# A change to a kernel

A Trainium2 kernel in raw Bass. Each change is traced through the code before it is run; then its result is given, and at the end why.

## The inputs

From the reference program:

~~~python
kernel_name = 'mk_conv_attn_hybrid_d2_conv_nhwc1024_r4_ac42e3'
~~~

The reference program's inputs, by name, type and shape:

~~~text
x: float32 [16, 16, 16, 256]
L0_conv_t: float32 [16]
L0_conv_weights1: float32 [16, 16, 16, 2]
L0_conv_ke_weights: float32 [4, 8, 32]
L0_conv_ke_bias: float32 [1, 1, 32]
L1_attn_W_q: float32 [256, 256]
L1_attn_W_k: float32 [256, 256]
L1_attn_W_v: float32 [256, 256]
L1_attn_W_o: float32 [256, 256]
L1_ffn_router_w: float32 [256, 8]
L1_ffn_w_fc: float32 [8, 256, 1024]
L1_ffn_w_proj: float32 [8, 1024, 256]
~~~

## The kernel

This version passes the check below. Parts that the changes do not touch are left out, as marked.

~~~python
from contextlib import ExitStack
import numpy as np
import concourse.bass as bass
from concourse import mybir
F32 = mybir.dt.float32
BF16 = mybir.dt.bfloat16
F32R = mybir.dt.float32r
I32 = mybir.dt.int32
ALU = mybir.AluOpType
ACT = mybir.ActivationFunctionType
AX_X = mybir.AxisListType.X
P = 128
B, HT, WI, D = 16, 16, 16, 256
TOK = B * HT * WI
SEQ = HT * WI
NT = TOK // P
DH = D // P
# ... lines 18 to 22 left out
CB = B // CHUNKS
CT = CB * DH
GN_EPS, LN_EPS = 1e-5, 1e-5
E, DFF = 8, 1024
FC = DFF // P
PICKS = 2
BATCHES = (0, 4), (4, 4), (8, 4), (12, 4)
# ... lines 30 to 32 left out
RIDE = 2 * E
VW = D + RIDE
WHERE = 3 * P
# ... lines 36 to 42 left out
ROW_W, ROW_ID = D, D + E
ROW = D + E + 1
REGION = TOK + GS
LATE = 3
RESIDENT = E - LATE
# ... lines 48 to 51 left out
assert (EARLY * SEQ * PICKS * RESIDENT // E - RESIDENT * (GS - 1) + GS - 1) // GS >= AHEAD
# ... lines 53 to 58 left out
TWO_PI = 2.0 * np.pi
PI_LOW = 3.1415925
def two_pi_parts():
    parts, rest = [], TWO_PI
    for _ in range(3):
        step = 2.0 ** (np.floor(np.log2(rest)) - 8)
        parts.append(float(np.floor(rest / step) * step))
        rest -= parts[-1]
    return parts + [float(np.float32(rest))]
# ... lines 68 to 70 left out
def split(a, parts):
    ends = np.cumsum(parts)
    return [a[:, int(end - n):int(end)] for end, n in zip(ends, parts)]
def constants():
# ... lines 75 to 99 left out
    return {
        "dft": dft.astype(f), "masks": masks.astype(f), "group": np.concatenate([np.kron(np.eye(P // 8), np.full((8, 8), 1 / n)) for n in (16, 8 * SEQ)], axis=1).astype(f),
# ... lines 102 to 104 left out
def hybrid_block(nc, x_tok_d, x_ch_d, time_in_d, conv_in_d, w_in_d, attn_in_d, w_ffn_d, c_ident_d, c_idft_d, c_fill_d,
                 c_ids_d, c_numbers_d, out_d, slots_d):
    with ExitStack() as ctx:
# ... lines 108 to 110 left out
        def place(area, name, shape, dt=F32):
            at = filled.setdefault(area, AREAS[area][0])
            size = -(-int(np.prod(shape[1:])) * 4 // 32) * 32
            assert at + size <= AREAS[area][1], (area, name)
            filled[area] = at + size
            return nc.alloc_sbuf_tensor_at(name, shape, dt, offset=start + at)
        EXPERT = (DH * DFF + FC * D) * 4
# ... lines 118 to 123 stand in the diff
            "always": (0, ALWAYS_BYTES),
            "softmax": (ALWAYS_BYTES, ALWAYS_BYTES + Z_BYTES),
            "h_low": (ALWAYS_BYTES, ALWAYS_BYTES + Z_BYTES),
            "ffn": (ALWAYS_BYTES + Z_BYTES, weights_at),
            "weights": (weights_at, end),
# ... lines 129 to 135 stand in the diff
        def tl(name, shape, dt=F32):
            return place("tail", name, shape, dt)
        def cv(name, shape, dt=F32):
            return place("conv", name, shape, dt)
        def ff(name, shape, dt=F32):
            return place("ffn", name, shape, dt)
        def ps(name):
            return ctx.enter_context(nc.psum_tensor(name, [P, 512], F32))
        def sem(name):
            return ctx.enter_context(nc.semaphore(name))
        ident = place("always", "ident", [P, P])
        slot_w = place("always", "slot_w", [P, GROUPS, 2])
        slot_id = place("always", "slot_id", [P, GROUPS, 2], I32)
        table = place("always", "table", [P, 4, GROUPS], I32)
        order = place("always", "order", [P, E], I32)
        add_id = place("always", "add_id", [P, 2], I32)
        warm = place("always", "warm", [P, 1])
# ... lines 153 to 185 left out
        zr = at("zr", [P, NG, B, HT])
        zi = at("zi", [P, NG, B, HT])
        at("between", [P, 24])
        x = at("x", [P, NT, D])
        power = tl("power", [P, 6])
        attn_in = tl("attn_in", [P, sum(ATTN_PARTS)])
        ident_in, causal, counting, experts, router = split(attn_in[:, :], ATTN_PARTS)
        counting = counting.rearrange("p (n q) -> p n q", n=2)
        ranks, regions = experts[:, 0:E], experts[:, E:2 * E]
        router = router.rearrange("p (h e) -> p h e", h=DH)
# ... lines 196 to 202 stand in the diff
        g_t = tl("g_t", [P, DH, SEQ])
        v_b = [place(area, f"v_b{n}", [P, 2, VW]) for n, area in enumerate(("tail", "attention"))]
        causal_16 = at("causal_16", [P, P], BF16)
        ident_16 = at("ident_16", [P, P], BF16)
        ids = at("ids", [P, NT], I32)
        fill = place("sent", "fill", [P, 2, ROW])
        rows = place("sent", "rows", [P, NT, ROW])
# ... lines 210 to 215 left out
        p_b = place("softmax", "p_b", [P, 3 * P])
        p_t = place("softmax", "p_t", [P, 3 * P])
# ... lines 218 to 232 left out
        before = tl("before", [P, E * BT])
# ... lines 234 to 237 left out
        slot = place("always", "slot", [P, PICKS, NT], I32)
        tail_f = tl("tail_f", [P, E])
        tail = place("always", "tail", [P, E], I32)
        numbers = place("always", "numbers", [P, FULL, E])
# ... lines 242 to 249 left out
        counts = place("always", "counts", [P, 5, E])
        expert_at = place("always", "expert_at", [P, E])
        region_at = place("always", "region_at", [P, E])
        steps_at = place("always", "steps_at", [P, 2, E])
        expert_step = steps_at[:, 1]
        done = place("always", "done", [P, E])
        offset = place("always", "offset", [P, 3, E + 1])
        half_units = place("always", "half_units", [P, 4, E])
        half_past = place("always", "half_past", [P, 3, HALVES, E])
        half_plan = place("always", "half_plan", [P, 5, HALVES])
        w_ffn = place("weights", "w_ffn", [P, E, DH * DFF + FC * D])
        h_low = [place("h_low", "h_lo0", [P, FC // 2, GS], F32R)]
# ... lines 262 to 272 left out
        psT1, psT2, psG, psV, psS, psP, psO, psI = banks = [ps(n) for n in (
            "psT1", "psT2", "psG", "psV", "psS", "psP", "psO", "psI")]
        ld_emb, ld_qkvo, ld_conv, ld_attn, ld_ident, ld_idft = (
            sem(n) for n in ("ld_emb", "ld_qkvo", "ld_conv", "ld_attn", "ld_ident", "ld_idft"))
        ld_x = [sem("ld_x_first"), sem("ld_x_rest")]
        ld_xc = [sem(f"ld_xc{c}") for c in range(CHUNKS)]
        emb_step, emb_ready, sin_ready, temb_mm, temb_step, temb_ready = (
            sem(n) for n in ("emb_step", "emb_ready", "sin_ready", "temb_mm", "temb_step", "temb_ready"))
        mix_built, wabs_step, wabs_ready, norm_mm, inv_step, inv_ready = (
            sem(n) for n in ("mix_built", "wabs_step", "wabs_ready", "norm_mm", "inv_step", "inv_ready"))
        qkvo_mm, qkvo_ready = sem("qkvo_mm"), sem("qkvo_ready")
        gn_raw, gn_stats, gn_mm, gn_sq, gn_var, gn_sd, gn_inv, gn_rs, gn_done, gn_done_dve = (
            sem(n) for n in ("gn_raw", "gn_stats", "gn_mm", "gn_sq", "gn_var", "gn_sd", "gn_inv", "gn_rs", "gn_done", "gn_done_dve"))
        dft_mm, z_ready, mix_mm, spec_ready = (sem(n) for n in ("dft_mm", "z_ready", "mix_mm", "spec_ready"))
        idft_step, idft_ready = sem("idft_step"), sem("idft_ready")
        spec_upper, idft_mm, x1_ready, xn_ready = (
            sem(n) for n in ("spec_upper", "idft_mm", "x1_ready", "xn_ready"))
        colsum_mm, route_w, vot_mm, vot_ready, ride_mm, ride_ready = (
# ... lines 291 to 296 stand in the diff
            sem(n) for n in ("mask_ready", "nmax_ready", "probs_ready", "pt_mm", "pt_ready", "pv_mm", "rinv_ready"))
        x2_ready, xn2_ready, ride_read, logits_ready, gap_scaled = (
            sem(n) for n in ("x2_ready", "xn2_ready", "ride_read", "logits_ready", "gap_scaled"))
        power_ready = sem("power_ready")
        ld_route, ld_numbers, ids_ready, pick_step, ones_ready = (
            sem(n) for n in ("ld_route", "ld_numbers", "ids_ready", "pick_step", "ones_ready"))
        pool_passed, dve_passed, sp_passed, act_passed = (
            sem(n) for n in ("pool_passed", "dve_passed", "sp_passed", "act_passed"))
        top_step, gap_ready, ratio_ready, weights_ready, before_ready = (
            sem(n) for n in ("top_step", "gap_ready", "ratio_ready", "weights_ready", "before_ready"))
        where_mm, where_read, slot_step, slot_ready = (
            sem(n) for n in ("where_mm", "where_read", "slot_step", "slot_ready"))
        stored_first, stored_next, stored_late, stored_last = (sem(n) for n in ("stored_first", "stored_next", "stored_late", "stored_last"))
        scattered_early, scattered_ending = sem("scattered_early"), sem("scattered_ending")
        spec_lower = sem("spec_lower")
        wabs_summed, exp_loaded = sem("wabs_summed"), sem("exp_loaded")
        known_added, known_mm, known_read, known_step, order_ready, first_step, first_ready, sorted_ready, located, row_ready = (
            sem(n) for n in ("known_added", "known_mm", "known_read", "known_step", "order_ready", "first_step", "first_ready", "sorted_ready", "located", "row_ready"))
        carry_ready = sem("carry_ready")
        half_step, halves_ready = sem("half_step"), sem("halves_ready")
        counts_mm, plan_step, plan_ready, filled_up, idle_stored = (
            sem(n) for n in ("counts_mm", "plan_step", "plan_ready", "filled_up", "idle_stored"))
        ld_w = sem("ld_w")
        xg_loaded, xg_t_mm, x_hi_ready, x_lo_ready, meta_read, up_mm, gelu_done, h_hi_ready, h_ready = (
            sem(n) for n in ("xg_loaded", "xg_t_mm", "x_hi_ready", "x_lo_ready", "meta_read", "up_mm", "gelu_done", "h_hi_ready", "h_ready"))
        fc_hi_ready, fc_lo_ready, pj_hi_ready, down_mm, y_ready, id_ready, y_added = (
            sem(n) for n in ("fc_hi_ready", "fc_lo_ready", "pj_hi_ready", "down_mm", "y_ready", "id_ready", "y_added"))
        pj_lo_ready = [sem(f"pj_lo_ready{a}") for a in range(2)]
        def gn_tile(c, n):
            at = (c * CB + n // DH) * SEQ
            return xc[:, n % DH, at:at + SEQ]
        def mix_bank(half, og):
            return (psS, psP, psO, (psI, psT1)[half])[og]
# ... lines 330 to 334 left out
        def on(b):
            return not isinstance(b, int) or 0 <= b < B
        def later(b):
            return not isinstance(b, int) or b > 0
        def weights_in(eng, n):
# ... lines 340 to 342 left out
            eng.dma_start(w_ffn[:, (n + LATE) % E, :],
# ... lines 344 to 368 left out
        def batch_at(last_and):
            return [j for j, (b, n) in enumerate(BATCHES) if b + n - 1 == last_and]
        def batch_of(b):
            return max(j for j, (first, n) in enumerate(BATCHES) if first <= b)
        def tiles_in(j):
            return 2 * BATCHES[j][1]
        def norms_in(k):
            return (0 if on(k - 2) else 2), (4 if on(k + 2) else 2)
        def counts_in(j):
            bank, at = (psI, 0) if j == len(BATCHES) - 1 else (psP, WHERE)
            return bank[:, at:at + E * tiles_in(j)]
# ... lines 380 to 387 left out
        def hidden_in(g, c):
            return (psG, psV, psT2, psT1)[c][:, :].rearrange("p (f n) -> p f n", f=2)[:, :, 0:parts_of(g) * P]
# ... lines 390 to 407 left out
        def _(sp):
# ... lines 409 to 418 left out
            for n, at in enumerate((slice(0, NT // 4), slice(NT // 4, NT))):
                sp.dma_start(x[:, at, :], x_tok_d.rearrange("(n p) d -> p n d", p=P)[:, at, :]).then_inc(ld_x[n], 16)
# ... lines 421 to 430 left out
            def store(b, landed):
                sp.wait_ge(x2_ready, b * 2 + 2)
                sp.dma_start(out_d[bass.ds(b * SEQ, SEQ)].rearrange("(s p) d -> p s d", p=P),
# ... lines 434 to 442 left out
            def gather(g):
                if g:
                    sp.wait_ge(xg_t_mm, g)
                    sp.wait_ge(meta_read, 2 * g)
                load_group(sp, g)
# ... lines 448 to 451 left out
            gather(0)
# ... lines 453 to 455 left out
            gather(1)
            gathered(1)
            weights_in(sp, 2)
            store(B - 1, stored_last)
            gather(2)
            gathered(2)
            weights_in(sp, 3)
# ... lines 463 to 474 stand in the diff
            sp.wait_ge(idle_stored, 16)
            gather(AHEAD)
            gathered(AHEAD)
            sp.wait_ge(xn2_ready, 2 * B)
            sp.wait_ge(pv_mm, B)
            for n in range(RESIDENT, E):
                weights_in(sp, n)
            sp.wait_ge(y_added, added_before(GROUPS))
        @block.gpsimd
        def _(pool):
# ... lines 485 to 510 left out
            nc.gpsimd.tensor_tensor(idft_parts[MC:2 * MC, :], idft[:, :], idft_parts[0:MC, :].bitcast(F32),
                                    ALU.subtract).then_inc(idft_ready, 1)
# ... lines 513 to 515 left out
            def root(k):
                first, end = norms_in(k)
                end += 2 if end == 4 else 0
                pool.wait_ge(var_ready, k + 3)
                nc.gpsimd.tensor_tensor(roots[:, k + 2, first:end], ve[:, first:end], power[:, first:end],
# ... lines 521 to 531 left out
            def pool_slot(k):
                if on(k - 2) or on(k + 2):
# ... lines 534 to 547 left out
            def add(g):
                n = parts_of(g)
                if later(g):
# ... lines 551 to 561 left out
            def proj_lower(g, halves=range(2)):
                planned(pool, g)
                e = pool.value_load(table[0:1, 0, bass.ds(g, 1)], min_val=0, max_val=E - 1)
                for a in halves:
                    pool.wait_ge(pj_hi_ready, g * 2 + a + 1)
                    nc.gpsimd.tensor_tensor(
                        pj_lo[:, 4 * a:4 * a + 4, :],
                        w_ffn[:, bass.ds(e, 1), (2 + a) * DFF:(3 + a) * DFF].rearrange("p a (c d) -> p (a c) d", d=D),
                        pj_hi[:, 4 * a:4 * a + 4, :].bitcast(F32), ALU.subtract).then_inc(pj_lo_ready[a], 1)
# ... lines 571 to 591 left out
        def _(act):
# ... lines 593 to 615 left out
            normalised(2, range(5, CT))
            normalised(3, range(CT - GN_BY_DVE))
            act.wait_ge(temb_ready, 1)
            nc.scalar.activation(tpow[:, :], tabs[:, :], ACT.Exp, scale=-1.0).then_inc(exp_loaded, 1)
            def copy(out, src, done, **kw):
                nc.scalar.activation(out, src, ACT.Copy, **kw).then_inc(done, 1)
            def normed_in(b):
# ... lines 623 to 628 stand in the diff
                copy(g_t[:, :, :], psG[:, :], gt_ready, scale=float(D) ** -0.5)
            def probs_out(b):
                act.wait_ge(pt_mm, b + 1)
                if later(b):
                    act.wait_ge(pv_mm, b)
                copy(p_t[:, :], psP[:, 0:3 * P], pt_ready)
            def values(b):
                act.wait_ge(v_mm, b + 1)
# ... lines 637 to 639 left out
                for s, bank in enumerate((psV, psT2)):
                    copy(v_b[b % 2][:, s, :], bank[:, 0:VW], v_ready)
            def pick_ratio(j):
                act.wait_ge(gap_scaled, j + 1)
                if later(j):
# ... lines 645 to 647 left out
            def softmax(b):
                act.wait_ge(nmax_ready, b + 1)
                if later(b):
# ... lines 651 to 656 left out
            def upper_spec(p):
                if p > 1:
                    act.wait_ge(idft_mm, 2 * p - 2)
                this = spec[:, p * 2 * SEQ:(p + 1) * 2 * SEQ]
                copy(spec_parts[0:MC, p % 2, :], this, spec_upper)
                copy(spec_parts[MC:2 * MC, p % 2, :], this, spec_upper)
# ... lines 663 to 668 left out
            def first_table():
                act.wait_ge(located, 1)
                copy(table[:, 0, 0:AHEAD], first_at[:, :], first_ready, bias=float(LATE))
                copy(table[:, 2, 0:AHEAD], first_at[:, :], first_ready, scale=16.0, bias=16.0)
# ... lines 673 to 679 left out
            def act_slot(k):
                if k == B:
                    x_upper(0)
                if on(k - 1):
# ... lines 684 to 689 left out
                    for j in batch_at(k - 4):
                        pick_ratio(j)
                if on(k):
                    keys_in(k)
                if on(k + 1):
                    if later(k + 1):
                        act.wait_ge(t1_mm, k + 1)
# ... lines 697 to 702 stand in the diff
                    proj_upper(0, 0)
                    for j in batch_at(k - 4):
                        pick_ratio(j)
                    gelu(0, 0)
                    act.wait_ge(stored_next, 16 * (EARLY + 5 - STORED_FIRST))
                    cast(0, 0)
                if on(k):
                    values(k)
                if on(k + 1):
                    normed_in(k + 1)
                if on(k - 3) and k < B:
# ... lines 714 to 716 left out
                if k % 2 == 0 and on(k + 4):
                    upper_spec(k // 2 + 2)
                if k == EARLY + 4:
                    act.wait_ge(sorted_ready, 1)
                    copy(order[:, :], expert_at[:, :], order_ready)
                    copy(region_at[:, :], expert_at[:, :], order_ready, scale=float(REGION))
# ... lines 723 to 733 left out
            def fc_upper(g, par, parts=range(DH), known=None):
# ... lines 735 to 738 left out
                for a in parts:
                    copy(fc_hi[par][:, a, :], w_ffn[:, bass.ds(e, 1), a * DFF:(a + 1) * DFF].rearrange("p a f -> p (a f)"),
                         fc_hi_ready)
            def proj_upper(g, a):
                e = expert_of(g)
                if later(g):
                    act.wait_ge(down_mm, g * 2 + a - 1)
                copy(pj_hi[:, 4 * a:4 * a + 4, :],
                     w_ffn[:, bass.ds(e, 1), (2 + a) * DFF:(3 + a) * DFF].rearrange("p a (c d) -> p (a c) d", d=D),
                     pj_hi_ready)
            def x_upper(g):
                act.wait_ge(xg_t_mm, g + 1)
                if later(g):
                    act.wait_ge(up_mm, g * 4)
                n = parts_of(g) * P
                copy(x_hi[:, :, 0:n], rows_bank(g)[:, :].rearrange("p (h n) -> p h n", h=DH)[:, :, 0:n], x_hi_ready)
# ... lines 755 to 758 left out
            def outputs(g):
                act.wait_ge(down_mm, g * 2 + 2)
                if later(g):
                    act.wait_ge(y_added, added_before(g))
                n = parts_of(g)
                for s, bank in enumerate((psP, psO)[:n]):
                    nc.scalar.activation(y[:, s, :], bank[:, 0:D], ACT.Copy,
                                         scale=slot_w[:, bass.ds(g, 1), s]).then_inc(y_ready, 2 // n)
            def cast(g, c):
                act.wait_ge(gelu_done, g * 4 + c + 1)
                copy(h_hi[:, 2 * c:2 * c + 2, :], hidden_in(g, c), h_hi_ready)
# ... lines 770 to 776 left out
            def act_group(g, par):
# ... lines 778 to 816 left out
                        outputs(g - 1)
                    gelu(g, 2)
                    gelu(g, 3)
                if g_on(g + 1) and not relieved(g):
                    x_upper(g + 1)
                if g_on(g + 2) and not (isinstance(g, int) and g + 2 <= AHEAD):
                    load_planned(g + 2)
                if g_on(g + 1):
# ... lines 825 to 831 stand in the diff
            copy(g_t[:, :, :], psT2[:, :], vot_ready)
            act.wait_ge(ride_mm, 1)
            nc.scalar.activation(vo_w[:, :, D:D + E], psT1[:, 0:DH * E].rearrange("p (h e) -> p h e", h=DH),
                                 ACT.Copy).then_inc(ride_ready, 1)
            run_attention(act, act_slot)
            run_groups(act, act_group)
            outputs(GROUPS - 1)
        @block.vector
        def _(dve):
            steps = [0]
            def link(ins):
                steps[0] += 1
# ... lines 844 to 849 stand in the diff
            dve.wait_ge(ld_emb, 16)
            a, turns, near = ang[:, 0, :], ang[:, 1, :], ang[:, 2, :]
            link(v.tensor_scalar(a, t_row[:, :], angles[:, 0:1], None, ALU.mult))
            link(v.tensor_scalar(turns, a, 1 / TWO_PI, MAGIC, ALU.mult, ALU.add))
            link(v.tensor_scalar(turns, turns, MAGIC, None, ALU.subtract))
            for turn in two_pi_parts():
                link(v.scalar_tensor_tensor(a, turns, -turn, a, ALU.mult, ALU.add))
            link(v.tensor_scalar(a, a, PI_LOW, -PI_LOW, ALU.min, ALU.max))
# ... lines 858 to 869 left out
            def time_weights():
                dve.wait_ge(temb_mm, 1)
                for c in range(2):
                    v.tensor_scalar(temb[:, c, :], psT1[:, c * HT:(c + 1) * HT], bias[:, c:c + 1], None,
# ... lines 874 to 888 left out
            def gn_variance(c):
                dve.wait_ge(gn_mm, c + 1)
                bank = gn_bank(c)
                v.tensor_copy(gmu[:, c, :], bank[:, CT:2 * CT]).then_inc(gn_sq, 1)
                dve.wait_ge(gn_sq, 2 * c + 1)
                v.tensor_tensor(gsq[:, c, :], bank[:, CT:2 * CT], gmu[:, c, :], ALU.mult).then_inc(gn_sq, 1)
                dve.wait_ge(gn_sq, 2 * c + 2)
                v.scalar_tensor_tensor(gvar[:, c, :], bank[:, 0:CT], GN_EPS, gsq[:, c, :], ALU.add,
                                       ALU.subtract).then_inc(gn_var, 1)
# ... lines 898 to 954 left out
            def sums_inverse(b):
                dve.wait_ge(probs_ready, b * 2 + 2)
                if later(b):
                    dve.wait_ge(logits_ready, b)
                v.reciprocal(rinv[:, :], rsum[:, :]).then_inc(rinv_ready, 1)
            def attn_out(b):
# ... lines 961 to 963 left out
                for s in range(2):
                    v.scalar_tensor_tensor(x_in[:, s, :], (psO, psT1)[s][:, 0:D], rinv[:, s:s + 1], x_in[:, s, :],
# ... lines 966 to 971 left out
            def variances(k):
                first, end = norms_in(k)
                dve.wait_ge(stats_ready, sum(on(n - 2) + on(n + 2) for n in range(-2, k + 1)))
                for n in range(first, end):
# ... lines 976 to 978 left out
                ins = v.tensor_scalar(ve[:, first:end], mv[:, first:end, 1], LN_EPS, None, ALU.add)
                if end == 4:
                    ins = v.tensor_scalar(ve[:, 4:6], mv[:, 2:4, 1], LN_EPS, None, ALU.add)
                ins.then_inc(var_ready, 1)
            def shifts(k):
                first, end = norms_in(k)
                dve.wait_ge(roots_ready, k + 3)
                v.scalar_tensor_tensor(shift[:, k + 2, first:end], mv[:, first:end, 0], -1.0, roots[:, k + 2, first:end],
                                       ALU.mult, ALU.mult).then_inc(shift_ready, 1)
            def normalise(b, k):
                alone(xn2_ready, 2 * b)
# ... lines 990 to 994 left out
            def highest(b):
                dve.wait_ge(s_mm, b + 1)
                if later(b):
# ... lines 998 to 1002 left out
            def ride_in(b):
                dve.wait_ge(v_ready, 2 * b + 2)
                v.tensor_tensor(ride[:, :, :], v_b[b % 2][:, :, D + E:VW], wide(roots[:, b, 4:6]), ALU.mult).then_inc(ride_read, 1)
            def logits_in(b):
                dve.wait_ge(ride_read, b + 1)
                at = 2 * (b - BATCHES[batch_of(b)][0])
                for s, bank in enumerate((psO, psT1)):
                    ins = v.scalar_tensor_tensor(logits[:, at + s, :], bank[:, D:D + E], rinv[:, s:s + 1], ride[:, s, :],
                                                 ALU.mult, ALU.add)
                ins.then_inc(logits_ready, 1)
            def pick(j, n):
# ... lines 1014 to 1033 left out
                if n == 1:
                    if later(j):
                        dve.wait_ge(ratio_ready, j)
                    v.tensor_tensor(gap[:, every], best[:, 1, every], best[:, 0, every], ALU.subtract).then_inc(gap_ready, 1)
# ... lines 1038 to 1043 left out
            def count_picks(j):
# ... lines 1045 to 1047 left out
                done = [3 * j]
                def then(ins):
                    done[0] += 1
                    ins.then_inc(before_ready, 1)
                    dve.wait_ge(before_ready, done[0])
                if later(j):
# ... lines 1054 to 1060 left out
                done[0] += 1
                dve.wait_ge(before_ready, done[0])
# ... lines 1063 to 1131 left out
            def order_counts():
# ... lines 1133 to 1135 left out
                known_then(v.tensor_tensor(expert_step[:, 0:E - 1], expert_at[:, 1:E], expert_at[:, 0:E - 1], ALU.subtract))
# ... lines 1137 to 1143 left out
            def first_ones():
                v.memset(done[:, :], 0.0).then_inc(first_step, 1)
# ... lines 1146 to 1148 left out
            def first_counts():
                first_then(v.tensor_scalar(first_groups, known_key[:, 0:RESIDENT], 1.0 / GS, (0.5 - GS / 2) / GS, ALU.mult, ALU.add))
                first_then(v.tensor_scalar(first_groups, first_groups, MAGIC, None, ALU.add))
                first_then(v.tensor_scalar(first_groups, first_groups, MAGIC, None, ALU.subtract))
# ... lines 1153 to 1157 left out
            def first_rows():
                some, n = slice(0, RESIDENT - 1), RESIDENT
                jump = steps_at[:, 0, some]
                first_then(v.tensor_copy(done[:, 0:1], first_ends[:, 0:1]))
                first_then(v.tensor_tensor(done[:, 1:n], first_ends[:, 1:n], first_ends[:, 0:n - 1], ALU.subtract))
                first_then(v.tensor_scalar(jump, expert_step[:, some], float(REGION), None, ALU.mult))
                first_then(v.scalar_tensor_tensor(jump, done[:, some], -float(GS), jump, ALU.mult, ALU.add))
                first_then(v.tensor_tensor(first_sum[:, :, :, some], first_past[:, :, some].unsqueeze(1).broadcast_to([P, 2, AHEAD, n - 1]),
                                           steps_at[:, :, some].unsqueeze(2).broadcast_to([P, 2, AHEAD, n - 1]), ALU.mult))
                first_then(v.tensor_reduce(first_plan[:, :, :], first_sum[:, :, :, some], AX_X, ALU.add))
                v.scalar_tensor_tensor(first_plan[:, 0, :], first_numbers, float(GS), first_plan[:, 0, :],
                                       ALU.mult, ALU.add).then_inc(row_ready, 1)
            def lower_spec(p):
                dve.wait_ge(spec_upper, 2 * p + 2)
                if p > 1:
                    dve.wait_ge(idft_mm, 2 * p - 2)
# ... lines 1174 to 1179 stand in the diff
                        alone(known_mm, 1)
                    where_in(j)
                    if j == KNOWN:
                        known_in()
                if on(k - 3) or on(k + 1):
                    shifts(k - 1)
                if on(k - 2):
                    alone(x2_ready, 2 * k - 2)
                    statistics(k - 2, 0)
                if not on(k + 2) and on(k - 2):
# ... lines 1190 to 1202 left out
                if k == B - 1:
                    alone(spec_upper, B)
                    fc_lower(0, 0, expert_of(0), range(0, 1))
                if on(k - 1):
# ... lines 1207 to 1216 left out
                if on(k + 2):
                    conv_out(k + 2)
                    alone(x1_ready, k + 3)
                    statistics(k + 2, 2)
                if on(k + 2):
# ... lines 1222 to 1228 left out
                    spec_of(1, 3)
                if on(k - 1):
                    attn_out(k - 1)
                if k == EARLY + 4:
                    first_counts()
                if k == B - 1:
                    fc_lower(0, 0, expert_of(0), range(1, DH))
# ... lines 1236 to 1241 stand in the diff
                    logits_in(k - 1)
                if k % 2 == 0 and on(k + 4):
                    lower_spec(k // 2 + 2)
                if k == EARLY + 2:
                    first_ones()
                if k == EARLY + 5:
                    first_rows()
# ... lines 1249 to 1257 left out
            n_slots, n_groups, ends, ones, whole = (counts[:, n] for n in range(5))
# ... lines 1259 to 1269 left out
            def plan_groups():
# ... lines 1271 to 1276 left out
                step(v.tensor_scalar(n_groups, n_groups, MAGIC, None, ALU.subtract))
            def plan_ends():
                step(v.tensor_tensor(n_groups, n_groups, done[:, :], ALU.subtract))
                step(v.tensor_tensor_scan(whole, ones, n_groups, 0.0, ALU.mult, ALU.add))
                step(v.tensor_scalar(ends, whole, float(REST), None, ALU.min))
                step(v.scalar_tensor_tensor(jump, done[:, :], float(GS), region_at[:, :], ALU.mult, ALU.add))
                step(v.tensor_scalar(off[:, 0:1], jump[:, 0:1], -1.0, None, ALU.mult))
                step(v.scalar_tensor_tensor(off[:, 1:E], ends[:, 0:E - 1], float(GS), jump[:, 1:E], ALU.mult, ALU.subtract))
                step(v.memset(off[:, E:E + 1], -BIG))
                step(v.tensor_tensor(jump, off[:, 1:E + 1], off[:, 0:E], ALU.subtract))
# ... lines 1287 to 1293 left out
            def plan_row_table():
                step(v.scalar_tensor_tensor(plan[:, 0, :], numbers[:, 0:REST, 0], float(GS), plan[:, 0, :], ALU.mult, ALU.subtract))
                step(v.tensor_scalar(plan[:, 0, :], plan[:, 0, :], off[:, 0:1], None, ALU.subtract))
# ... lines 1297 to 1307 left out
            def plan_weight_table():
                step(v.tensor_scalar(plan[:, 3, :], plan[:, 2, :], float(RESIDENT), float(-E), ALU.is_ge, ALU.mult))
                step(v.scalar_tensor_tensor(plan[:, 3, :], plan[:, 2, :], float(LATE), plan[:, 3, :], ALU.add, ALU.add))
# ... lines 1311 to 1322 left out
            def half_counts():
                half(v.tensor_scalar(units, n_slots, 1.0 / UNIT, 63.5 / UNIT, ALU.mult, ALU.add))
                half(v.tensor_scalar(units, units, MAGIC, None, ALU.add))
                half(v.tensor_scalar(units, units, MAGIC, None, ALU.subtract))
                half(v.tensor_copy(twice[:, 0:1], ends[:, 0:1]))
                half(v.tensor_tensor(twice[:, 1:E], ends[:, 1:E], ends[:, 0:E - 1], ALU.subtract))
                half(v.tensor_tensor(twice, twice, done[:, :], ALU.add))
                half(v.tensor_scalar(twice, twice, 2.0, None, ALU.mult))
                half(v.tensor_tensor(left, units, twice, ALU.subtract))
                half(v.tensor_scalar(left, left, 0.0, None, ALU.max))
            def half_ends_in():
                half(v.tensor_tensor_scan(half_ends, ones, left, 0.0, ALU.mult, ALU.add))
                half(v.tensor_tensor(left, left, half_ends, ALU.subtract))
# ... lines 1336 to 1342 left out
                half(v.tensor_tensor(next_h, next_h, past_h, ALU.subtract))
# ... lines 1344 to 1349 left out
            def half_weights():
                half(v.tensor_tensor(base_h, next_h, expert_at[:, :].unsqueeze(1).broadcast_to([P, HALVES, E]), ALU.mult))
                half(v.tensor_reduce(expert, base_h, AX_X, ALU.add))
                half(v.tensor_copy(table[:, 3, FULL:GROUPS], expert))
                half(v.tensor_reduce(position, past_h, AX_X, ALU.add))
                half(v.tensor_scalar(position, position, float(E - 1), None, ALU.min))
                half(v.tensor_scalar(weights_of, position, float(RESIDENT), float(-E), ALU.is_ge, ALU.mult))
                half(v.scalar_tensor_tensor(weights_of, position, float(LATE), weights_of, ALU.add, ALU.add))
                half(v.tensor_copy(table[:, 0, FULL:GROUPS], weights_of))
                half(v.tensor_scalar(landed, position, 16.0, 16.0, ALU.mult, ALU.add))
# ... lines 1360 to 1367 stand in the diff
                    lower(fc_lo[par][:, a, :], w_ffn[:, bass.ds(e, 1), a * DFF:(a + 1) * DFF].rearrange("p a f -> p (a f)"),
                          fc_hi[par][:, a, :], fc_lo_ready)
            def x_lower(g):
                dve.wait_ge(x_hi_ready, g + 1)
                n = parts_of(g) * P
                lower(x_lo[:, :, 0:n], rows_bank(g)[:, :].rearrange("p (h n) -> p h n", h=DH)[:, :, 0:n], x_hi[:, :, 0:n], x_lo_ready)
            def hidden(g, c):
                dve.wait_ge(gelu_done, g * 4 + c + 1)
# ... lines 1376 to 1379 left out
                lower(h_low[c // 2][:, c % 2 * 2:c % 2 * 2 + 2, 0:n], h, h_hi[:, 2 * c:2 * c + 2, 0:n], h_ready)
            def proj_lower(g, halves):
                e = expert_of(g)
                for a in halves:
                    dve.wait_ge(pj_hi_ready, g * 2 + a + 1)
                    lower(pj_lo[:, 4 * a:4 * a + 4, :],
                          w_ffn[:, bass.ds(e, 1), (2 + a) * DFF:(3 + a) * DFF].rearrange("p a (c d) -> p (a c) d", d=D),
                          pj_hi[:, 4 * a:4 * a + 4, :], pj_lo_ready[a])
            def slot_meta(g):
                at = dve.value_load(table[0:1, 3, bass.ds(g, 1)], min_val=0, max_val=E - 1) + ROW_W
                n = parts_of(g)
                alone(xg_loaded, g * 16 + 16)
                v.tensor_copy(slot_w[:, bass.ds(g, 1), 0:n].rearrange("p a s -> p s a"), xg[:, 0:n, bass.ds(at, 1)]).then_inc(meta_read, 1)
                v.tensor_copy(slot_id[:, bass.ds(g, 1), 0:n].rearrange("p a s -> p s a"),
                              xg[:, 0:n, ROW_ID:ROW_ID + 1].bitcast(I32)).then_inc(meta_read, 1)
            def between(g, c):
# ... lines 1396 to 1409 left out
                if g == 0 and c == 1:
                    pick(last, 0)
                    alone(stored_late, 32)
                    alone(xn2_ready, 2 * B - 2)
                if g == 1 and c == 1:
                    alone(counts_mm, 1)
# ... lines 1416 to 1470 left out
                    hidden(g, 1)
                    slot_meta(g + 1)
                    hidden(g, 2)
                    hidden(g, 3)
                    x_lower(g + 1)
            dve.wait_ge(spec_ready, WI)
            lower_spec(0)
# ... lines 1478 to 1483 stand in the diff
            statistics(B - 1, 0)
            variances(B + 1)
            run_groups(dve, dve_group)
        @block.tensor
        def _(pe):
            mm = nc.tensor.matmul
            pe.wait_ge(ld_emb, 16)
            pe.wait_ge(sin_ready, 1)
            mm(psT1[:, 0:HT], temb_rw[:, :], emb[:, :], start=True, stop=True)
            mm(psT1[:, HT:2 * HT], temb_iw[:, :], emb[:, :], start=True, stop=True).then_inc(temb_mm, 1)
            pe.wait_ge(ld_conv, 16)
            def group_means(c):
# ... lines 1496 to 1498 left out
                bank = gn_bank(c)
                for n in range(2):
                    mm(bank[:, 0:2 * CT], group[:, 0, :], gst[:, c, :, 3 * n:3 * n + 2].rearrange("p n k -> p k n"),
                       start=(n == 0), stop=False)
                mm(bank[:, 0:CT], group[:, 1, :], gst[:, c, :, 2], start=False, stop=False)
                mm(bank[:, 0:CT], group[:, 1, :], gst[:, c, :, 5], start=False, stop=True).then_inc(gn_mm, 1)
            def fold(w, m, bank):
                for a in range(DH):
                    for e in range(DH):
                        ins = mm(bank[:, a * D:(a + 1) * D], w[:, e, a * P:(a + 1) * P], m[:, e, :],
                                 start=(e == 0), stop=(e == DH - 1))
                ins.then_inc(qkvo_mm, 1)
            def spectra(half, groups=range(NG)):
                cols = slice(half * SEQ // 2, (half + 1) * SEQ // 2)
                for g in groups:
                    for j in range(4):
                        for hh in range(DH):
                            ins = mm(banks[g][32 * j:32 * j + 32, cols], dft[:, hh, :],
                                     xc[:, hh, :].rearrange("p (n i) -> p i n", i=WI)[:, 4 * g + j, cols],
                                     start=(hh == 0), stop=(hh == DH - 1))
# ... lines 1519 to 1524 left out
            for og in range(NG):
                ins = mm(psI[:, og * HT:(og + 1) * HT],
# ... lines 1527 to 1540 left out
            def mix_of(half, og):
                if half:
                    pe.wait_ge(spec_ready, min(4 * og + 4, 12))
                if half and og == NG - 1:
                    pe.wait_ge(ride_ready, 1)
                for g in range(NG):
                    for n, (w, z) in enumerate(((mix_r, zr), (mix_i, zi))):
                        if og == 0:
                            pe.wait_ge(z_ready, 2 * g + n + 1)
                        ins = mm(mix_bank(half, og)[:, 0:B // 2 * HT],
# ... lines 1551 to 1559 left out
            def idft_of(b):
# ... lines 1561 to 1563 left out
                if later(b):
                    pe.wait_ge(x1_ready, b)
                at = b % 2 * SEQ
                for s in range(2):
                    ins = mm(psI[:, s * D:(s + 1) * D], spec_parts[:, p % 2, at + s * P:at + (s + 1) * P], idft_parts[:, :],
                             start=True, stop=True)
                ins.then_inc(idft_mm, 1)
            def transposes(b):
# ... lines 1572 to 1577 stand in the diff
                                                  xn[:, s, hh * P:(hh + 1) * P], ident[:, :])
# ... lines 1579 to 1597 stand in the diff
                pe.wait_ge(before_ready, 3 * j + 3)
                if j:
                    pe.wait_ge(where_read, j)
                pe.wait_ge(pt_ready, min(sum(BATCHES[j]) + 2, B))
                if j == len(BATCHES) - 1:
                    pe.wait_ge(x_lo_ready, 1)
                bank = counts_in(j)
                mm(bank, counting[:, 0, :], picked[:, 0:t, :].rearrange("p t e -> p e t"), start=True, stop=False)
                mm(bank, counting[:, 1, :], before[:, 0:E * t], start=False, stop=True).then_inc(where_mm, 1)
            def scores(b):
                pe.wait_ge(gt_ready, b + 1)
                if later(b):
# ... lines 1610 to 1612 left out
                for s in range(2):
                    block = psS[:, s * P:(2 * s + 1) * P]
                    q = [g_t[:, hh, s * P:(s + 1) * P] for hh in range(DH)]
                    keys = [xn_t[b % 2][:, hh, 0:(s + 1) * P] for hh in range(DH)]
                    mm(block, q[0], keys[0], start=True, stop=False)
                    mm(block[:, s * P:(s + 1) * P], ident_16[:, :], causal_16[:, :], start=False, stop=False)
                    ins = mm(block, q[1], keys[1], start=False, stop=True)
                ins.then_inc(s_mm, 1)
            def probs_t(b):
                pe.wait_ge(probs_ready, b * 2 + 2)
                if later(b):
# ... lines 1624 to 1631 left out
            def attend(b):
                pe.wait_ge(pt_ready, b + 1)
                pe.wait_ge(v_ready, 2 * b + 2)
                if later(b):
                    pe.wait_ge(logits_ready, b)
                here = v_b[b % 2][:, :, 0:D + E]
                mm(psO[:, 0:D + E], p_t[:, 0:P], here[:, 0, :], start=True, stop=True)
                mm(psT1[:, 0:D + E], p_t[:, P:2 * P], here[:, 0, :], start=True, stop=False)
                mm(psT1[:, 0:D + E], p_t[:, 2 * P:3 * P], here[:, 1, :], start=False, stop=True).then_inc(pv_mm, 1)
            def count_known():
                pe.wait_ge(known_added, 1)
# ... lines 1643 to 1649 stand in the diff
                if on(k):
                    query_keys(k)
                    values(k)
                if k == B:
                    up(0, 0, range(0, 1))
                if on(k - 1):
                    probs_t(k - 1)
                if k == B:
                    up(0, 0, range(1, 2))
                if on(k + 2):
# ... lines 1660 to 1666 left out
                if on(k + 1):
                    transposes(k + 1)
                if on(k - 1):
# ... lines 1670 to 1672 left out
                if on(k):
# ... lines 1674 to 1678 left out
            def riders():
                pe.wait_ge(vot_ready, 1)
                pe.wait_ge(route_w, 1)
                for hh in range(DH):
                    for a in range(DH):
                        ins = mm(psT1[:, hh * E:(hh + 1) * E], g_t[:, a, hh * P:(hh + 1) * P], vo_w[:, a, D + E:VW],
                                 start=(a == 0), stop=(a == DH - 1))
                ins.then_inc(ride_mm, 1)
            def count_all():
                pe.wait_ge(carry_ready, 1)
                mm(counts_bank(), counting[:, 1, :], carry[:, :], start=True, stop=True).then_inc(counts_mm, 1)
            def three(w_hi, w_lo, m_hi, m_lo):
                return (w_hi, m_hi), (w_hi, m_lo), (w_lo, m_hi)
            def x_transposes(g):
                pe.wait_ge(xg_loaded, g * 16 + 16)
                if later(g):
# ... lines 1695 to 1697 left out
                for hh in range(DH):
                    for s in range(parts_of(g)):
                        ins = nc.tensor.transpose(rows_bank(g)[:, hh * GS + s * P:hh * GS + (s + 1) * P],
                                                  xg[:, s, hh * P:(hh + 1) * P], ident[:, :])
                ins.then_inc(xg_t_mm, 1)
            def up(g, par, chunks=range(FC // 2)):
                pe.wait_ge(x_lo_ready, g + 1)
                for f in range(2 * chunks[0], 2 * chunks[-1] + 2):
                    c = f // 2
                    if c == 1 and not later(g):
                        pe.wait_ge(v_ready, 2 * B)
                    if c == 3 and not later(g):
                        pe.wait_ge(logits_ready, B)
                    if f % 2 == 0 and later(g):
                        pe.wait_ge(h_ready, g * 4 + c - 3)
                    n = 0
                    for w, m in three(fc_hi[par], fc_lo[par], x_hi, x_lo):
                        for hh in range(DH):
                            if f == 0 and w is fc_hi[par] and n < DH:
                                pe.wait_ge(fc_hi_ready, g * 2 + hh + 1)
                            if f == 0 and w is fc_lo[par]:
                                pe.wait_ge(fc_lo_ready, g * 2 + hh + 1)
                            ins = mm(hidden_in(g, c)[:, f % 2, :], w[:, hh, f * P:(f + 1) * P], m[:, hh, 0:parts_of(g) * P],
# ... lines 1721 to 1724 left out
            def down(g):
                if later(g):
# ... lines 1727 to 1729 left out
                for f in range(FC):
# ... lines 1731 to 1734 left out
                    for s, bank in enumerate((psP, psO)[:parts_of(g)]):
                        for n, (w, m) in enumerate(three(h_hi[:, f], low_of(f), pj_hi, pj_lo)):
                            ins = mm(bank[:, 0:D], w[:, s * P:(s + 1) * P], m[:, f, :],
# ... lines 1738 to 1753 left out
            fold(wv, wo_t, psT1)
            fold(wq, wk, psG)
            for hh in range(DH):
                ins = mm(psV[:, 0:E], counting[:, 1, :], router[:, hh, :], start=(hh == 0), stop=(hh == DH - 1))
            ins.then_inc(colsum_mm, 1)
            mix_of(1, 0)
            pe.wait_ge(qkvo_ready, 1)
            for a in range(DH):
                for hh in range(DH):
                    ins = nc.tensor.transpose(psT2[:, a * SEQ + hh * P:a * SEQ + (hh + 1) * P],
                                              vo_w[:, hh, a * P:(a + 1) * P], ident[:, :])
# ... lines 1765 to 1813 left out
~~~

## The check

Each version is built for the chip and then run in the instruction-level simulator with its race detector on. The run must end, and the outputs must be finite and agree with the reference within bounds. A version can fail by a data race, a semaphore race, a deadlock, NaN or inf, wrong values, a read of memory that it has not written, or a refusal by the build. The simulator fills memory that was never written with NaN and refuses most reads of bytes that still belong to an earlier tile.

## Change 1, to the kernel above

~~~diff
--- before.py
+++ after.py
@@ -118,6 +118,7 @@
         ALWAYS_BYTES = 5216
         Z_BYTES = NG * B * HT * 4
         SENT_BYTES = 36064
+        PARTS_BYTES = 4 * DH * D * 4 + 2 * DH * VW * 4
         end = (nc.sbuf_usable_end - start - 64) // 32 * 32
         weights_at = end - E * EXPERT
         AREAS = {
@@ -129,7 +130,8 @@
             "attention": (ALWAYS_BYTES, weights_at),
             "tail": (weights_at, weights_at + LATE * EXPERT - SENT_BYTES),
             "sent": (weights_at + LATE * EXPERT - SENT_BYTES, weights_at + LATE * EXPERT),
-            "conv": (weights_at + LATE * EXPERT, end),
+            "conv": (weights_at + LATE * EXPERT, end - PARTS_BYTES),
+            "parts": (end - PARTS_BYTES, end),
         }
         def at(name, shape, dt=F32):
             return place("attention", name, shape, dt)
@@ -196,7 +198,9 @@
         spec = at("spec", [MC, TOK])
         spec_parts = at("spec_parts", [3 * MC, 2, 2 * SEQ], F32R)
         idft_parts = at("idft_parts", [3 * MC, D], F32R)
-        qk_w = at("qk_w", [P, DH, D])
+        qk_hi, qk_lo = (place("parts", n, [P, DH, D], F32R) for n in ("qk_hi", "qk_lo"))
+        vo_hi, vo_lo = (place("parts", n, [P, DH, VW], F32R) for n in ("vo_hi", "vo_lo"))
+        xn_hi, xn_lo = (place("parts", n, [P, DH, SEQ], F32R) for n in ("xn_hi", "xn_lo"))
         vo_w = at("vo_w", [P, DH, VW])
         xn = at("xn", [P, 2, D])
         xn_t = [at(f"xn_t{n}", [P, DH, SEQ]) for n in range(2)]
@@ -291,6 +295,8 @@
             sem(n) for n in ("colsum_mm", "route_w", "vot_mm", "vot_ready", "ride_mm", "ride_ready"))
         stats_ready, mv_ready, var_ready, roots_ready, shift_ready = (
             sem(n) for n in ("stats_ready", "mv_ready", "var_ready", "roots_ready", "shift_ready"))
+        qk_lower, vo_upper, vo_lower, xn_upper, xn_lower = (
+            sem(n) for n in ("qk_lower", "vo_upper", "vo_lower", "xn_upper", "xn_lower"))
         t1_mm, xnt_ready, g_mm, gt_ready, v_mm, v_ready, s_mm = (
             sem(n) for n in ("t1_mm", "xnt_ready", "g_mm", "gt_ready", "v_mm", "v_ready", "s_mm"))
         mask_ready, nmax_ready, probs_ready, pt_mm, pt_ready, pv_mm, rinv_ready = (
@@ -463,12 +469,12 @@
             gather(3)
             gathered(3)
             weights_in(sp, 4)
-            gather(4)
             sp.wait_ge(plan_ready, 1)
             for e in range(E):
                 at_row = sp.value_load(tail[0:1, e:e + 1], min_val=e * REGION, max_val=e * REGION + TOK)
                 sp.dma_start(slots_d[bass.ds(at_row, GS)].rearrange("(s p) r -> p s r", p=P),
                              fill[:, :, :]).then_inc(filled_up, 16)
+            gather(4)
             gather(5)
             planned(sp, AHEAD)
             slots_there(sp)
@@ -623,6 +629,9 @@
                 act.wait_ge(t1_mm, b + 1)
                 if b > 1:
                     act.wait_ge(s_mm, b - 1)
+                if later(b):
+                    act.wait_ge(v_mm, b)
+                copy(xn_hi[:, :, :], psG[:, :], xn_upper)
                 copy(xn_t[b % 2][:, :, :], psG[:, :], xnt_ready)
             def keys_in(b):
                 act.wait_ge(g_mm, b + 1)
@@ -697,6 +706,10 @@
                     normalise(k + 1, k, 2, xn, xn_ready)
                 if on(k - 1):
                     probs_out(k - 1)
+                if k == -1:
+                    act.wait_ge(ride_ready, 1)
+                    act.wait_ge(route_w, 1)
+                    copy(vo_hi[:, :, :], vo_w[:, :, :], vo_upper)
                 if k == B:
                     normalise(k - 3, k, 0, rows[:, 2 * k - 6:2 * k - 4, :], xn2_ready)
                     act.wait_ge(stored_first, 16 * (STORED_FIRST + 1))
@@ -825,7 +838,7 @@
                     proj_upper(g + 1, 0)
             act.wait_ge(spec_ready, WI)
             upper_spec(0)
-            for n, (w, bank) in enumerate(((vo_w, psT1), (qk_w, psG))):
+            for n, (w, bank) in enumerate(((vo_w, psT1), (qk_hi, psG))):
                 act.wait_ge(qkvo_mm, n + 1)
                 nc.scalar.activation(w[:, :, 0:D], bank[:, :].rearrange("p (h d) -> p h d", h=DH), ACT.Copy).then_inc(qkvo_ready, 1)
             act.wait_ge(vot_mm, 1)
@@ -844,6 +857,8 @@
                 ins.then_inc(emb_step, 1)
                 dve.wait_ge(emb_step, steps[0])
             v = nc.vector
+            def lower(out, whole, upper, done):
+                v.tensor_tensor(out, whole, upper.bitcast(F32), ALU.subtract).then_inc(done, 1)
             def alone(s, value):
                 dve.wait_ge(s, value)
                 dve.sem_inc(dve_passed, 1)
@@ -1174,6 +1189,11 @@
                 this = spec[:, p * 2 * SEQ:(p + 1) * 2 * SEQ]
                 v.tensor_tensor(spec_parts[2 * MC:, p % 2, :], this, spec_parts[0:MC, p % 2, :].bitcast(F32),
                                 ALU.subtract).then_inc(spec_lower, 1)
+            def normed_lower(b):
+                if later(b):
+                    alone(v_mm, b)
+                dve.wait_ge(xn_upper, b + 1)
+                lower(xn_lo[:, :, :], psG[:, :].rearrange("p (h n) -> p h n", h=DH), xn_hi[:, :, :], xn_lower)
             def dve_slot(k):
                 for j in batch_at(k - 4):
                     if j == KNOWN:
@@ -1236,6 +1256,11 @@
                     conv_rows_gone(dve)
                     dve.sem_inc(dve_passed, 1)
                     x_lower(0)
+                if k == -1:
+                    dve.wait_ge(vo_upper, 1)
+                    lower(vo_lo[:, :, :], vo_w[:, :, :], vo_hi[:, :, :], vo_lower)
+                if on(k + 1):
+                    normed_lower(k + 1)
                 if on(k):
                     highest(k)
                 if on(k - 1):
@@ -1360,8 +1385,6 @@
                 v.tensor_copy(table[:, 2, FULL:GROUPS], landed).then_inc(halves_ready, 1)
             def expert_of(g):
                 return dve.value_load(table[0:1, 0, bass.ds(g, 1)], min_val=0, max_val=E - 1)
-            def lower(out, whole, upper, done):
-                v.tensor_tensor(out, whole, upper.bitcast(F32), ALU.subtract).then_inc(done, 1)
             def fc_lower(g, par, e, parts=range(DH)):
                 for a in parts:
                     dve.wait_ge(fc_hi_ready, g * 2 + a + 1)
@@ -1478,6 +1501,8 @@
             dve.wait_ge(colsum_mm, 1)
             v.scalar_tensor_tensor(vo_w[:, :, D + E:VW], psV[:, 0:E].unsqueeze(1).broadcast_to([P, DH, E]), -1.0 / D, router,
                                    ALU.mult, ALU.add).then_inc(route_w, 1)
+            dve.wait_ge(qkvo_ready, 2)
+            lower(qk_lo[:, :, :], psG[:, :].rearrange("p (h d) -> p h d", h=DH), qk_hi[:, :, :], qk_lower)
             dve.wait_ge(ld_x[0], 16)
             run_attention(dve, dve_slot)
             alone(x2_ready, 2 * B)
@@ -1572,6 +1597,8 @@
                 pe.wait_ge(xn_ready, b * 2 + 2)
                 if later(b):
                     pe.wait_ge(gt_ready, b)
+                else:
+                    pe.wait_ge(qk_lower, 1)
                 for hh in range(DH):
                     for s in range(2):
                         ins = nc.tensor.transpose(psG[:, hh * SEQ + s * P:hh * SEQ + (s + 1) * P],
@@ -1579,19 +1606,22 @@
                 ins.then_inc(t1_mm, 1)
             def query_keys(b):
                 pe.wait_ge(xnt_ready, b + 1)
+                pe.wait_ge(xn_lower, b + 1)
                 for a in range(DH):
-                    for hh in range(DH):
-                        ins = mm(psG[:, a * SEQ:(a + 1) * SEQ], qk_w[:, hh, a * P:(a + 1) * P], xn_t[b % 2][:, hh, :],
-                                 start=(hh == 0), stop=(hh == DH - 1))
+                    for n, (w, m) in enumerate(three(qk_hi, qk_lo, xn_hi, xn_lo)):
+                        for hh in range(DH):
+                            ins = mm(psG[:, a * SEQ:(a + 1) * SEQ], w[:, hh, a * P:(a + 1) * P], m[:, hh, :],
+                                     start=(n == 0 and hh == 0), stop=(n == 2 and hh == DH - 1))
                 ins.then_inc(g_mm, 1)
             def values(b):
                 pe.wait_ge(xnt_ready, b + 1)
                 if later(b):
                     pe.wait_ge(v_ready, 2 * b)
                 for s, bank in enumerate((psV, psT2)):
-                    for hh in range(DH):
-                        ins = mm(bank[:, 0:VW], xn_t[b % 2][:, hh, s * P:(s + 1) * P], vo_w[:, hh, :],
-                                 start=(hh == 0), stop=(hh == DH - 1))
+                    for n, (w, m) in enumerate(three(xn_hi, xn_lo, vo_hi, vo_lo)):
+                        for hh in range(DH):
+                            ins = mm(bank[:, 0:VW], w[:, hh, s * P:(s + 1) * P], m[:, hh, :],
+                                     start=(n == 0 and hh == 0), stop=(n == 2 and hh == DH - 1))
                 ins.then_inc(v_mm, 1)
             def count_before(j):
                 t = tiles_in(j)
@@ -1643,7 +1673,9 @@
                 mm(psP[:, KNOWN_AT:KNOWN_AT + E], counting[:, 1, :], carry_known[:, :], start=True, stop=True).then_inc(known_mm, 1)
             def pe_slot(k):
                 if k == 0:
-                    pe.wait_ge(qkvo_ready, 2)
+                    pe.wait_ge(qk_lower, 1)
+                    pe.wait_ge(vo_upper, 1)
+                    pe.wait_ge(vo_lower, 1)
                     pe.wait_ge(mask_ready, 2)
                 if k == 1:
                     pe.wait_ge(spec_ready, 2 * WI)
~~~

### Trace

1. The diff, hunk by hunk.
 - A new 12544-byte area "parts" is cut from the top of "conv".
 - `qk_w` gives way to `qk_hi/lo`, `vo_hi/lo` and `xn_hi/lo`, all F32R.
 - Five semaphores are added.
 - SP: `gather(4)` moves behind the `plan_ready` wait and the fill loop.
 - ACT: `normed_in` gains a `v_mm` wait and a copy psG→`xn_hi`. Slot -1 copies `vo_w`→`vo_hi`. The fold copy goes to `qk_hi`.
 - DVE: `lower` is defined earlier. `qk_lo`, `vo_lo` and `normed_lower` (reads psG) are added.
 - PE: `transposes(0)` waits for `qk_lower`. `query_keys` and `values` become three-product sums. Slot 0 waits for the new parts.

2. Space. DH=2, D=SEQ=256, VW=272. Four tiles take 2·256·4=2048 bytes and two take 2·272·4=2176, each a multiple of 32. The sum is 8192+4352=12544, equal to `PARTS_BYTES`. EXPERT is (2048+2048)·4=16384, so "conv" keeps 5·16384−12544=69376 bytes. Its full tile list is left out, so that total cannot be formed.

3. Is "parts" overwritten by expert weights while attention still reads it? It lies within `w_ffn` slot 7, which `weights_in(sp, 4)` fills through `(n + LATE) % E`. Before it stands `gather(3)`, with `sp.wait_ge(xg_t_mm, g)` at 3 and `meta_read` at 6. The third increment comes from `x_transposes(2)`, issued on PE after the attention matmuls. The Trainium skill's tensor-engine page states that matmuls start and complete in program order. The last `values(15)` has therefore read `xn_*` and `vo_*`, and DVE's last write to `xn_lo` was awaited by `query_keys(15)`. Closed.

4. Who writes `qk_hi` and `qk_lo` first? ACT copies psG after `qkvo_mm` 2 and raises `qkvo_ready` to 2. DVE waits `dve.wait_ge(qkvo_ready, 2)`, then subtracts `qk_hi` from psG. PE's `transposes(0)`, the next printed user of psG, takes `pe.wait_ge(qk_lower, 1)`. ACT has finished with psG by then, and PE cannot overwrite it early. The removed `qkvo_ready` wait at slot 0 is implied by `qk_lower`.

5. `vo_hi`: columns 0:256 of `vo_w` come from the fold copy, 256:264 from the ride copy, and 264:272 from DVE. The copy waits `ride_ready` 1 and `route_w` 1. The ride copy follows the fold copy in ACT's FIFO, and its data also goes through `vot_mm`. DVE waits `vo_upper`; PE's slot 0 waits `vo_upper` and `vo_lower`. All 272 columns are ready before `values(0)`.

6. Reuse of `xn_hi` and `xn_lo`. For b=1, ACT waits `v_mm` 1 and DVE takes `alone(v_mm, 1)`, so `values(0)` has read both. For b=15 the numbers are 15 and 15. `query_keys(b)` precedes `values(b)` on PE, so it is covered too. DVE's read of `xn_hi` for b precedes `xn_lower` b+1, which PE awaits before `v_mm` b+1. No overwrite is open here.

7. Does the slot order deadlock? In slot k, PE runs `query_keys(k)`, `values(k)`, `probs_t(k-1)`, `transposes(k+1)`, then the attend and score work. DVE runs `attn_out(k-1)`, then `normed_lower(k+1)`, then `highest(k)`. `normed_lower(k+1)` needs `v_mm` k+1 and `xn_upper` k+2, and the latter needs `t1_mm` k+2. Slot 0 needs `v_mm` 1 and `xn_upper` 2; slot 14 needs 15 and 16. The printed lines put those producers ahead of `highest(k)`, and `query_keys(k)` needs only `xn_lower` k+1 from DVE's slot k-1. No cycle is visible.

8. The products. `three` gives hi·hi, hi·lo, lo·hi. Each region starts at n=0, hh=0 and stops at n=2, hh=1, so six matmuls form one group. Widths 256 and 272 fit a bank. The dropped lo·lo term is small. Values look sound.

9. Moved `gather(4)`: could SP wait for `plan_ready` while DVE waits for group 4's rows? `slot_meta(4)`, run in group 3, needs `xg_loaded` 80, so `plan_ready` must rise before that point. Its call site in `between` is left out. Only `g == 1 and c == 1` with `counts_mm` is printed as the start of planning. This is possible, but not decided by printed lines.

10. `normed_in(b)` now makes two reads of one bank: `copy(xn_hi[:, :, :], psG[:, :], xn_upper)` and then `copy(xn_t[b % 2][:, :, :], psG[:, :], xnt_ready)`. DVE waits only `dve.wait_ge(xn_upper, b + 1)` and then reads `psG[:, :]` in `lower(xn_lo...)`. What orders DVE's read with ACT's second copy? `xn_upper` rises at the end of the first copy. `xnt_ready` is awaited by PE, not in `normed_lower`. ACT does not wait for `xn_lower` either.

11. Trip b=0: after `t1_mm` 1, ACT finishes `xn_hi` and raises `xn_upper` to 1. ACT begins the 512-column copy into `xn_t[0]`, and DVE begins its 512-column subtract from the same psG bank on all 128 partitions. b=7 and b=15 behave alike, at `xn_upper` 8 and 16. `alone(v_mm, b)` is older and adds no order. The Trainium skill's PSUM page states that ScalarE and VectorE on one bank and quadrant collide even when both only read, and that colliding reads return wrong data. Both accesses start from the same event, so overlap is the expected schedule.

12. PE's next write to psG, in `query_keys(b)`, waits both `xnt_ready` and `xn_lower`, so there is no write hazard. The finding is purely the two-engine read of one bank.

13. Weighing: the unordered ACT and DVE reads of psG recur on every batch and would be met first, at slot -1. The moved `gather(4)` is only a possible hang, and the "conv" shrink only a possible refusal. What remains doubtful is whether the detector counts two reads of a bank as a conflict. If it does not, the rest of the change appears well ordered. The forecast is a PSUM bank conflict on psG between the `xn_t` copy and the `xn_lo` subtract.

Verdict before the run: it fails with a data race (chance of passing: 46 in 100).

### Result

The version failed with a data race.

~~~text
PsumBankConflict: PSUM bank conflict (core 0): DVE READ(psG) and the earlier Activation READ(psG) both use PSUM bank 2, partitions 0-31, and nothing orders them: the earlier instruction is Activation instruction #47 and engine DVE is only synchronized with Activation instructions through #46.
Prior Instruction I-1741 : ACT Activation out=[dt.float32@xn_t0_99_set:[[512, 128], [1, 512]]] in=[dt.float32@psG_set:[[512, 128], [1, 512]], 0, 1, 0] func=ActivationFunctionType.Copy  update:S[xnt_ready]++1
Current Instruction I-4479 : DVE TensorTensor wait:S[xn_upper]>=1 out=[dt.float32r@xn_lo_96_set:[[512, 128], [1, 512]]] in=[dt.float32@psG_set:[[512, 128], [1, 512]], dt.float32@xn_hi_95_set:[[512, 128], [1, 512]]] op=AluOpType.subtract  update:S[xn_lower]++1
~~~

## Trying a fix

Step 10 found it: Activation #47 is the `xn_t0` copy raising `xnt_ready`, while DVE's `xn_lo` subtract waits only `xn_upper`>=1, reaching #46. The subtract must follow ACT's last psG read; swapping the copies makes `xn_upper` that event without another wait.

~~~diff
--- before.py
+++ after.py
@@ -632,6 +632,6 @@
                 if later(b):
                     act.wait_ge(v_mm, b)
+                copy(xn_t[b % 2][:, :, :], psG[:, :], xnt_ready)
                 copy(xn_hi[:, :, :], psG[:, :], xn_upper)
-                copy(xn_t[b % 2][:, :, :], psG[:, :], xnt_ready)
             def keys_in(b):
                 act.wait_ge(g_mm, b + 1)
~~~

With `xn_upper` raised by the second copy, DVE reads psG after both ACT reads. PE reaches `xn_hi` through `xn_lower`, which `query_keys` awaits before `values`, and psG is rewritten only then. No count or space total changes. The remaining risk is hidden later: the moved `gather(4)` may deadlock if `plan_ready` rises after `slot_meta(4)`, since the planning calls are left out. Chance of passing: 71 in 100.

The patched version passed the check.

The run confirms that raising `xn_upper` from the second copy orders both ACT reads before DVE's subtract; the patched version was not run on a chip. The patch cures the fault: the subtract no longer overlaps the `xn_t` copy, and the rest of the change stays. "must follow" is too strong: the subtract needs to follow only the `xn_hi` copy, and the `xn_t` copy may come before or after it as long as a wait orders the two. Adding `dve.wait_ge(xnt_ready, b + 1)` in `normed_lower` would also order them; that was not run.

## Why change 1 failed

The rule is from the PSUM page of the Trainium skill: two engines on one bank and quadrant at once collide, reads against reads included. Before the change, `normed_in` had one copy out of psG and DVE had no `normed_lower`, so ACT's read had no partner there.

A run on a chip would be harmed if the reads overlap: that page reports wrong data for colliding reads and a run ending with status 1004. This kernel on a chip is not run.

The trace in hindsight. The forecast was right. Steps 10 and 11 decided it, and they hold. The doubt in step 13, "whether the detector counts two reads of a bank as a conflict", is settled: it does. Step 9 rested on left-out lines; the patched version keeps the moved `gather(4)` and passes, so in the simulator that is no hang. The "conv" total of step 2, also on left-out lines, is settled as well: the area shrink stays and the build succeeds.

To carry over. When a change adds a second engine's read of a PSUM bank, check that every access the first engine makes to the same bank and quadrant, later reads included, is ordered either before or after it, because two reads of one bank and quadrant also collide.
